# A change to a kernel

A Trainium2 kernel in raw Bass. Each change is traced through the code before it is run; then its result is given, and at the end why.

## The inputs

From the reference program:

~~~python
kernel_name = 'mk_prb_d1_jaxref_r8_a93fec'
_drawn_inputs = setup_inputs
def setup_inputs(seed: int=0):
    np.random.seed(seed)
    _w = jnp.asarray
    def _L0_attn_setup():
        import jax, jax.numpy as jnp
        import numpy as np
        import math
        FEATURE_DIM = 128
        NUM_HEADS = 16
        HEAD_SIZE = FEATURE_DIM // NUM_HEADS
        key = jax.random.key(seed)
        ks = jax.random.split(key, 5)
        B, T, C = (4, 256, FEATURE_DIM)
        scale = 1.0 / math.sqrt(C)
        x = jax.random.normal(ks[0], (B, T, C), dtype=jnp.float32)
        W_qkv = jax.random.uniform(ks[1], (3 * C, C), jnp.float32, -scale, scale)
        b_qkv = jax.random.uniform(ks[2], (3 * C,), jnp.float32, -scale, scale)
        W_out = jax.random.uniform(ks[3], (C, C), jnp.float32, -scale, scale)
        b_out = jax.random.uniform(ks[4], (C,), jnp.float32, -scale, scale)
        return {'x': x, 'W_qkv': W_qkv, 'b_qkv': b_qkv, 'W_out': W_out, 'b_out': b_out}
    _L0_attn_in = _L0_attn_setup()
    def _L0_ffn_setup():
        import jax, jax.numpy as jnp
        import numpy as np
        BLOCK = 16
        _GRID = jnp.array([0.0, 0.5, 1.0, 1.5, 2.0, 3.0, 4.0, 6.0], dtype=jnp.float32)
        _MID = jnp.array([0.25, 0.75, 1.25, 1.75, 2.5, 3.5, 5.0], dtype=jnp.float32)
        def fp4_quant_dequant(x):
            shape = x.shape
            xb = x.reshape(shape[:-1] + (shape[-1] // BLOCK, BLOCK))
            scale = jnp.max(jnp.abs(xb), axis=-1, keepdims=True) / 6.0
            scale = jnp.maximum(scale, jnp.float32(1e-12))
            xn = xb / scale
            idx = jnp.searchsorted(_MID, jnp.abs(xn))
            q = _GRID[idx] * jnp.sign(xn) * scale
            return q.reshape(shape)
        def fp4_linear(x, w):
            xq = fp4_quant_dequant(x)
            wq = fp4_quant_dequant(w)
            return jnp.einsum('bsk,nk->bsn', xq, wq)
        key = jax.random.key(seed)
        k1, k2, k3, k4 = jax.random.split(key, 4)
        H, I = (128, 352)
        x = jax.random.normal(k1, (4, 512, H), dtype=jnp.float32)
        w_gate = jax.random.normal(k2, (I, H), dtype=jnp.float32) * 0.02
        w_up = jax.random.normal(k3, (I, H), dtype=jnp.float32) * 0.02
        w_down = jax.random.normal(k4, (H, I), dtype=jnp.float32) * 0.02
        return {'x': x, 'w_gate': w_gate, 'w_up': w_up, 'w_down': w_down}
    _L0_ffn_in = _L0_ffn_setup()
    _d = {'L0_attn_x': _L0_attn_in['x'], 'L0_attn_W_qkv': _L0_attn_in['W_qkv'], 'L0_attn_b_qkv': _L0_attn_in['b_qkv'], 'L0_attn_W_out': _L0_attn_in['W_out'], 'L0_attn_b_out': _L0_attn_in['b_out'], 'L0_ffn_w_gate': _L0_ffn_in['w_gate'], 'L0_ffn_w_up': _L0_ffn_in['w_up'], 'L0_ffn_w_down': _L0_ffn_in['w_down']}
    _x0 = _d['L0_attn_x']
    _d['L0_attn_x'] = jax.random.normal(jax.random.fold_in(jax.random.key(seed), 1), (4, 1024, 128), dtype=_x0.dtype)
    del _x0
    return _d
def setup_inputs(seed=0):
    import zlib
    import numpy as np
    out = dict(_drawn_inputs(seed))
    spreads = {}
    factors = {'L0_attn_W_qkv': 3.095,
     'L0_ffn_w_gate': 5.652,
     'L0_ffn_w_up': 5.494,
     'L0_ffn_w_down': 5.517,
     'L0_attn_b_qkv': 3.08}
    for name, (base, spread) in spreads.items():
        noise = np.random.default_rng([zlib.crc32(name.encode()), seed]).standard_normal(out[name].shape)
        drawn = base * np.exp(spread * noise) if base else spread * noise
        out[name] = jnp.asarray(drawn.astype(out[name].dtype))
    for name, factor in factors.items():
        out[name] = (out[name] * factor).astype(out[name].dtype)
    return out
~~~

## The kernel

This version passes the check below. Parts that the changes do not touch are left out, as marked.

~~~python
from contextlib import ExitStack
import concourse.bass as bass
from concourse import mybir
F32 = mybir.dt.float32
BF16 = mybir.dt.bfloat16
I32 = mybir.dt.int32
ALU = mybir.AluOpType
ACT = mybir.ActivationFunctionType
AX_X = mybir.AxisListType.X
P = 128
B, T, C = 4, 1024, 128
H, HS = 16, 8
FF = 352
BLOCK = 16
TILES = B * T // P
BT = T // P
CT = 4
CW = CT * P
CHUNKS = TILES // CT
HG = 4
GB = H // HG
GROUPS = B * GB
FT = [(0, 128), (128, 128), (256, 96)]
EPS = 1e-5
SCALE = HS ** -0.5
QPART = [0, 0, 1, 1, 0, 2]
KPART = [0, 1, 0, 1, 2, 0]
NPAIR = len(QPART)
PARTS = 3
KROWS = NPAIR * HS
MROWS = 3
SROWS = KROWS + MROWS
HALF_Q = 16
ORDER = (1, 3, 0, 2)
STEPS = 2 * BT
LEAD = 12
LATE = STEPS - LEAD + 1
LATE_ORDER = (1, 0, 3, 2)
UNITS = {5: 1, 6: 1, 7: 1, 8: 2, 9: 2, 10: 1, 11: 1, 12: 1, 13: 1, 14: 1, 15: 1}
PSLOTS = 4
STACK_DMAS = 4
HB = CT * FF // BLOCK
WSTEPS, XSTEPS, HSTEPS = 9, 9, 7
FIRST_JOB, JOBS = 4, 4
ENTRIES = STEPS * HG + JOBS
def wait(eng, sem, value):
    if not (isinstance(value, int) and value <= 0):
        eng.wait_ge(sem, value)
def entry(s, j):
    return s * HG + j + max(0, min(s - FIRST_JOB, JOBS))
def build(nc, x, wqkv, bqk_in, bv_in, wout, bout, wgate, wup, wdown, out):
    x_t = x.rearrange("b (n p) c -> p (b n) c", p=P)
    out_t = out.rearrange("b (n p) c -> p (b n) c", p=P)
    stacks_dram = nc.dram_tensor("stacks_dram", (2, 2, 2 * GROUPS, KROWS, 2 * CW), BF16).ap()
    o_dram = nc.dram_tensor("o_dram", (GROUPS, P, T), F32).ap()
    rden_dram = nc.dram_tensor("rden_dram", (GROUPS, HG, T), F32).ap()
    rowmax_dram = nc.dram_tensor("rowmax_dram", (2, MROWS, 32, P), BF16).ap()
    with ExitStack() as ctx:
        def sb(name, shape, dt):
            return ctx.enter_context(nc.sbuf_tensor(name, shape, dt))
        def sem(name):
            return ctx.enter_context(nc.semaphore(name))
        bank = [ctx.enter_context(nc.psum_tensor(f"bank{i}", [P, 512], F32)) for i in range(3)]
        mxbank = [ctx.enter_context(nc.psum_tensor(f"mxbank{i}", [P, 1024], F32)) for i in range(2)]
        obank = ctx.enter_context(nc.psum_tensor("obank", [P, 512], F32))
# ... lines 66 to 73 left out
        def carve(of, n, m):
            room = rooms[of]
            at = room[1]
            room[1] += n * m
            assert room[1] <= room[0].shape[1]
            return room[0][:, at:at + n * m].rearrange("p (n m) -> p n m", n=n)
        x_all = sb("x_all", [P, TILES, C], F32)
# ... lines 81 to 93 left out
        spread = sb("spread", [P, P], F32)
        att = carve("h_all", 2, 512)
        arec = carve("h_all", 2, 512)
        res = carve("h_all", CHUNKS, CT * P)
        WN = 6 * P + FF
# ... lines 99 to 128 left out
        o_e = sb("o_e", [P, 2, 512], F32)
# ... lines 130 to 145 left out
        parts_out = [sem(f"parts_out{half}") for half in range(2)]
        gate_up_psum, silu_ready, gated = sem("gate_up_psum"), sem("silu_ready"), sem("gated")
        h_scales, h_scaled, h_binades, h_step = sem("h_scales"), sem("h_scaled"), sem("h_binades"), sem("h_step")
        hq_ready, bias_added, res_ready = sem("hq_ready"), sem("bias_added"), sem("res_ready")
        ones_in, vg_zero = sem("ones_in"), sem("vg_zero")
        stacks_in, max_psum, max_read, max_step = sem("stacks_in"), sem("max_psum"), sem("max_read"), sem("max_step")
        mxT_ready = sem("mxT_ready")
        mrow_ready, mrow_out, qrow_in = sem("mrow_ready"), sem("mrow_out"), sem("qrow_in")
        score_psum, probs_ready, pv_done, o_evac, vg_ready = sem("score_psum"), sem("probs_ready"), sem("pv_done"), sem("o_evac"), sem("vg_ready")
        o_out, den_in, rden_ready, rden_out = sem("o_out"), sem("den_in"), sem("rden_ready"), sem("rden_out")
        oT_in, att_ready, den_psum, proj_psum = [sem(f"oT_in{b}") for b in range(B)], sem("att_ready"), sem("den_psum"), sem("proj_psum")
        last_step, last_ready = sem("last_step"), sem("last_ready")
        out_ready, out_done = sem("out_ready"), sem("out_done")
        def ring(G, e):
            at = e - entry(LATE, 0)
            if G < GROUPS - 1 or at < 0:
                return bank[e % 3]
            if at % 4 == 3:
                return mxbank[1][:, 512:1024]
            return bank[(entry(LATE, 0) + at % 4) % 3]
        def order(G, s):
            return LATE_ORDER if G == GROUPS - 1 and s >= LATE else ORDER
        def blocks(ap):
            return ap.rearrange("p (n k) -> p n k", k=BLOCK)
        def block_scales(dve, src, n, scales, at, done):
            am, sc, r0, rs = (scales[:, i, 0:n] for i in range(4))
            nc.vector.tensor_reduce(am, blocks(src), AX_X, ALU.max, apply_absolute_value=True).then_inc(quant_step, 1)
            dve.wait_ge(quant_step, at + 1)
            nc.vector.tensor_scalar(sc, am, 1.0 / 6.0, 1e-12, ALU.mult, ALU.max).then_inc(quant_step, 1)
            dve.wait_ge(quant_step, at + 2)
            nc.vector.reciprocal(r0, sc).then_inc(quant_step, 1)
            dve.wait_ge(quant_step, at + 3)
            nc.vector.tensor_scalar(rs, r0, 1.0 - 2.0 ** -23, None, ALU.mult).then_inc(done, 1)
        def times_scale(engine, dst, src, scale, n):
            return engine.tensor_tensor(blocks(dst), blocks(src), scale.unsqueeze(2).to_broadcast([P, n, BLOCK]), ALU.mult)
        def binades(a, b):
            return nc.vector.tensor_scalar(b.bitcast(I32), a.bitcast(I32), 0x7F800000, None, ALU.bitwise_and)
        def round_offset(b):
            return nc.vector.tensor_scalar(b, b, 1.0, 1.5 * 2.0 ** 22, ALU.max, ALU.mult)
        def h_chunk(c):
            return h_all[:, bass.ds(c * (CT * FF), CT * FF)]
        block = ctx.enter_context(nc.Block())
        @block.sync
        def _(sp):
            Q = TILES // 4
            sp.dma_start(x_all[:, 0:Q, :], x_t[:, 0:Q, :]).then_inc(x_in[0], 16)
            sp.wait_ge(wpad_ok, 1)
            f2, rows2 = FT[2]
# ... lines 194 to 199 left out
            for i in range(1, 4):
                sp.dma_start(x_all[:, i * Q:(i + 1) * Q, :], x_t[:, i * Q:(i + 1) * Q, :]).then_inc(x_in[1], 16)
            sp.dma_start(wqkvT[:, :, :], wqkv).then_inc(b_in, 16)
            sp.dma_start(bqk[:, :], bqk_in).then_inc(b_in, 16)
# ... lines 204 to 215 left out
            def store_parts(b, half):
                c = b * 2 + half
                for qk, order in enumerate((QPART, KPART)):
                    sp.wait_ge(part3, c * 2 + qk + 1)
                    for j, part in enumerate(order):
                        dst = stacks_dram[qk, half, b * (2 * GB):(b + 1) * (2 * GB), HS * j:HS * (j + 1), :]
                        sp.dma_start(dst, qk_p[:, half, qk, part, :]).then_inc(parts_out[half], 16)
            def load_stacks(G, par):
                for p in range(2):
                    for qk, dst in enumerate((qst, kst)):
                        sp.dma_start(dst[64 * p:64 * p + KROWS, par, :, :, :],
                                     stacks_dram[qk, :, G * 2 + p, :, :].rearrange("h r t -> r h t")).then_inc(stacks_in, 16)
            def max_rows(G, half, par):
                u = G * 2 + half
                sp.wait_ge(mrow_ready, u + 1)
                for j in range(MROWS):
                    dst = rowmax_dram[half, j, :, :].rearrange("n (a t) -> a n t", a=4)
                    sp.dma_start(dst, mrow[:, half, j, :]).then_inc(mrow_out, 16)
                sp.wait_ge(mrow_out, (u + 1) * (MROWS * 16))
                for p in range(2):
                    src = rowmax_dram[half, :, 8 * p:8 * p + 8, :].rearrange("j n t -> j (n t)")
                    sp.dma_start(qst[64 * p + KROWS:64 * p + SROWS, par, half, :, :], src).then_inc(qrow_in, 16)
            def store_sums(G, half):
                sp.wait_ge(o_evac, G * 2 + half + 1)
                sp.dma_start(o_dram[G, :, half * 512:(half + 1) * 512], o_e[:, half, :]).then_inc(o_out, 16)
            def flat(dram, G):
                return dram[G, :, :].rearrange("h (a t) -> (h a) t", t=HG * T // P)
            def load_dens(G, par):
                wait(sp, o_out, (G + 1) * 32)
                src = o_dram[G, HS:P:32, :].rearrange("h (a t) -> h a t", t=HG * T // P)
                sp.dma_start(den[:, par, :], src).then_inc(den_in, 16)
            def store_rdens(G, par):
                sp.wait_ge(rden_ready, G + 1)
                sp.dma_start(flat(rden_dram, G), rden[:, par, :]).then_inc(rden_out, 16)
            def load_batch(b, groups=GB):
                heads, these = groups * HG, slice(b * GB, b * GB + groups)
                src = o_dram[these, :, :].rearrange("g (k r) t -> (g k) r t", r=32)[:, 0:HS, :]
                sp.dma_start(oT[0:heads * HS, b, :], src).then_inc(oT_in[b], 16)
                rd = rden_dram[these, :, :].rearrange("g h t -> (g h) t")
                sp.dma_start(rdenT[0:heads * HS, b, :], rd.unsqueeze(1).to_broadcast([heads, HS, T])).then_inc(oT_in[b], 16)
            def store_result(c):
                sp.wait_ge(out_ready, c + 1)
                sp.dma_start(out_t[:, c * CT:(c + 1) * CT, :],
                             res[:, c, :].rearrange("p (n c) -> p n c", n=CT)).then_inc(out_done, 16)
            def group(G, par, first, last):
                if not last:
                    wait(sp, score_psum, G * ENTRIES)
                    load_stacks(G + 1, 1 - par)
                if not first:
                    store_sums(G - 1, 1)
                if last:
                    sp.wait_ge(rden_out, (GROUPS - GB) * 16)
                    sp.wait_ge(hq_ready, CHUNKS)
                    load_batch(B - 2)
                    load_dens(G - 1, 1 - par)
                max_rows(G, 1, par)
                if not first and not last:
                    load_dens(G - 1, 1 - par)
                if G % GB == GB - 1 and GB < G < GROUPS - 1:
                    b = G // GB - 1
                    sp.wait_ge(rden_out, (b + 1) * (GB * 16))
                    load_batch(b)
                if not last:
                    store_sums(G, 0)
                if not first:
                    store_rdens(G - 1, 1 - par)
                if not last:
                    max_rows(G + 1, 0, 1 - par)
# ... lines 284 to 292 left out
                sp.wait_ge(parts_out[half], B * (2 * NPAIR * 16))
            max_rows(0, 0, 0)
            group(0, 0, True, False)
            for G in range(1, GROUPS):
                group(G, G % 2, False, G == GROUPS - 1)
            sp.wait_ge(rden_out, (GROUPS - 1) * 16)
            load_batch(B - 1, GB - 1)
            for c in range(CHUNKS):
                store_result(c)
            sp.wait_ge(out_done, 16 * CHUNKS)
        @block.gpsimd
        def _(pool):
            nc.gpsimd.memset(w_nat[:, 0:6 * P], 1.0).then_inc(wpad_ok, 1)
            nc.gpsimd.memset(ident[:, :], 0.0).then_inc(ident_z, 1)
            pool.wait_ge(ident_z, 1)
            nc.gpsimd.affine_select(out=ident[:, :], in_=ident[:, :], compare_op=ALU.not_equal, fill=1.0,
                                    base=0, pattern=[[-1, P]], channel_multiplier=1).then_inc(ident_ok, 1)
            nc.gpsimd.memset(v_all[:, :, :, :, HS:HS + 1], 1.0)
            nc.gpsimd.memset(minus_ones[:, :], -1.0)
# ... lines 312 to 320 left out
            def scale_h(c):
                pool.wait_ge(h_scales, c + 1)
                wait(pool, hq_ready, c)
                times_scale(nc.gpsimd, h_a, h_chunk(c), amax_h[:, 3, :], HB).then_inc(h_scaled, 1)
            def round_h(c):
                pool.wait_ge(h_binades, c + 1)
                nc.gpsimd.tensor_tensor(h_a, h_a, h_b, ALU.add).then_inc(h_step, 1)
                pool.wait_ge(h_step, c * 2 + 1)
                nc.gpsimd.tensor_tensor(h_a, h_a, h_b, ALU.subtract).then_inc(h_step, 1)
            def restore_h(c):
                pool.wait_ge(h_step, c * 2 + 2)
                times_scale(nc.gpsimd, hq[:, :, :].rearrange("p n f -> p (n f)"), h_a, amax_h[:, 1, :],
                            HB).then_inc(hq_ready, 1)
            down, downs = slice(6 * P, WN), slice(6 * P // BLOCK, WN // BLOCK)
            def scale_down():
                pool.wait_ge(gated, CHUNKS * CT)
                times_scale(nc.gpsimd, w_a[:, down], w_nat[:, down], amax_w[:, 3, downs], FF // BLOCK).then_inc(w_scaled, 1)
            def round_down():
                pool.wait_ge(w_binades, 1)
                nc.gpsimd.tensor_tensor(w_a[:, down], w_a[:, down], w_b[:, down], ALU.add).then_inc(w_rounded, 1)
                pool.wait_ge(w_rounded, 1)
                nc.gpsimd.tensor_tensor(w_a[:, down], w_a[:, down], w_b[:, down], ALU.subtract).then_inc(w_rounded, 1)
                pool.wait_ge(w_rounded, 2)
                times_scale(nc.gpsimd, w_nat[:, down], w_a[:, down], amax_w[:, 1, downs], FF // BLOCK).then_inc(wd_ready, 1)
            def add_bias(G):
                if G == 0:
                    pool.wait_ge(bias_folded, 1)
                xs = x_all[:, G * 2:G * 2 + 2, :]
                nc.gpsimd.tensor_tensor(xs, xs, bout_b[:, :].unsqueeze(1).to_broadcast([P, 2, P]),
                                        ALU.add).then_inc(bias_added, 1)
            def add_ffn(G):
                pool.wait_ge(probs_ready, G * ENTRIES + entry(FIRST_JOB + JOBS - 1, HG) + 1)
                pool.wait_ge(bias_added, G + 1)
                xs, k = x_all[:, G * 2:G * 2 + 2, :], G % 2 * 2
                nc.gpsimd.tensor_tensor(xs, xs, ffn[:, k:k + 2, :], ALU.add).then_inc(res_ready, 1)
            def group_values(G, par):
                wait(pool, pv_done, (G - 1) * STEPS)
                nc.gpsimd.tensor_copy(v_g[:, par, :, :, 0:HS + 1], v_all[:, G, :, :, :]).then_inc(vg_ready, 1)
# ... lines 359 to 372 left out
            def group(G, par, last):
                if not last:
                    group_values(G + 1, 1 - par)
                max_parts(G, 1)
                add_bias(G)
                if G % 2 == 0 and G < GROUPS - 2:
                    scale_h(G // 2 + 1)
                if G % 2 == 1 and not last:
                    round_h(G // 2 + 1)
                add_ffn(G)
                if not last:
                    max_parts(G + 1, 0)
                if G % 2 == 1 and not last:
                    restore_h(G // 2 + 1)
# ... lines 387 to 398 left out
        def _(dve):
            def statistics(i):
                for k in range(8):
                    s = nc.vector.bn_stats(stats[:, i * 8 + k, :], x_all[:, i * 8 + k, :])
                s.then_inc(stat_step, 1)
# ... lines 404 to 458 left out
            def down_offset():
                down = slice(6 * P, WN)
                dve.wait_ge(w_scaled, 1)
                binades(w_a[:, down], w_b[:, down]).then_inc(wd_binades, 1)
                dve.wait_ge(wd_binades, 1)
                round_offset(w_b[:, down]).then_inc(w_binades, 1)
            def scales_x(c):
                dve.wait_ge(xn_ready, c + 1)
                block_scales(dve, xn[:, c % 2, :], CW // BLOCK, amax, WSTEPS + c * XSTEPS, quant_step)
            xa, xb = q_tmp[:, 0, :], q_tmp[:, 1, :]
            def offset_x(c):
                at = WSTEPS + c * XSTEPS
                dve.wait_ge(quant_step, at + 4)
                times_scale(nc.vector, xa, xn[:, c % 2, :], amax[:, 3, :], CW // BLOCK).then_inc(quant_step, 1)
                dve.wait_ge(quant_step, at + 5)
                binades(xa, xb).then_inc(quant_step, 1)
                dve.wait_ge(quant_step, at + 6)
                round_offset(xb).then_inc(quant_step, 1)
            def round_x(c):
                at = WSTEPS + c * XSTEPS
                dve.wait_ge(quant_step, at + 7)
                nc.vector.tensor_tensor(xa, xa, xb, ALU.add).then_inc(quant_step, 1)
                dve.wait_ge(quant_step, at + 8)
                nc.vector.tensor_tensor(xa, xa, xb, ALU.subtract).then_inc(quant_step, 1)
            def restore_x(c):
                dve.wait_ge(quant_step, WSTEPS + (c + 1) * XSTEPS)
                wait(dve, xqT_psum, c - 1)
                times_scale(nc.vector, xq[:, c % 2, :], xa, amax[:, 1, :], CW // BLOCK).then_inc(xq_ready, 1)
            def remainders(c):
                for qk in range(2):
                    dve.wait_ge(part1, c * 2 + qk + 1)
                    nc.vector.scalar_tensor_tensor(out=qk_r[:, qk, :], in0=(bank[1], obank)[qk][:, :],
                                                   scalar=bqk[:, qk:qk + 1], in1=qk_p[:, c % 2, qk, 0, :],
                                                   op0=ALU.add, op1=ALU.subtract).then_inc(rem1, 1)
            def third_parts(c):
                for qk in range(2):
                    dve.wait_ge(part2, c * 2 + qk + 1)
                    nc.vector.tensor_tensor(qk_p[:, c % 2, qk, 2, :], qk_r[:, qk, :], qk_p[:, c % 2, qk, 1, :],
                                            ALU.subtract).then_inc(part3, 1)
            def gate(c, k):
                at = (c * CT + k) * FF
                dve.wait_ge(silu_ready, c * CT + k + 1)
                nc.vector.tensor_tensor(h_all[:, at:at + FF], silu[:, k, :], mxbank[k % 2][:, 512:512 + FF],
                                        ALU.mult).then_inc(gated, 1)
            HALF = CT * FF // 2
            def h_steps(c):
                return WSTEPS + CHUNKS * XSTEPS + c * HSTEPS
            def amax_part(c, n):
                wait(dve, hq_ready, c)
                src = h_all[:, c * 2 * HALF + n * HALF:c * 2 * HALF + (n + 1) * HALF]
                nc.vector.tensor_reduce(amax_h[:, 0, n * (HB // 2):(n + 1) * (HB // 2)], blocks(src), AX_X, ALU.max,
                                        apply_absolute_value=True).then_inc(quant_step, 1)
            def scale_and_inverse(c):
                am, sc, r0 = (amax_h[:, i, :] for i in range(3))
                dve.wait_ge(quant_step, h_steps(c) + 2)
                nc.vector.tensor_scalar(sc, am, 1.0 / 6.0, 1e-12, ALU.mult, ALU.max).then_inc(quant_step, 1)
                dve.wait_ge(quant_step, h_steps(c) + 3)
                nc.vector.reciprocal(r0, sc).then_inc(quant_step, 1)
            def shrink_inverse(c):
                dve.wait_ge(quant_step, h_steps(c) + 4)
                nc.vector.tensor_scalar(amax_h[:, 3, :], amax_h[:, 2, :], 1.0 - 2.0 ** -23, None,
                                        ALU.mult).then_inc(h_scales, 1)
            def binades_part(c, n):
                dve.wait_ge(h_scaled, c + 1)
                these = slice(n * HALF, (n + 1) * HALF)
                binades(h_a[:, these], h_b[:, these]).then_inc(quant_step, 1)
            def offset_part(c, n):
                dve.wait_ge(quant_step, h_steps(c) + 6 + n)
                these = slice(n * HALF, (n + 1) * HALF)
                s = round_offset(h_b[:, these])
                s.then_inc(quant_step if n == 0 else h_binades, 1)
# ... lines 530 to 572 left out
            def maxima(G, half, lo, hi):
                for n in range(lo, hi):
                    col = (n % 2) * 8 + (n // 2 % 2) * 4 + n // 4
                    dve.wait_ge(max_psum, G * 32 + half * 16 + n + 1)
                    nc.vector.tensor_reduce(mx[:, half, col:col + 1], mxbank[n % 2][:, :], AX_X,
                                            ALU.max).then_inc(max_read, 1)
            def turn_maxima(G, half):
                u = G * 2 + half
                dve.wait_ge(max_read, u * 16 + 16)
                wait(dve, mrow_ready, u - 1)
                nc.vector.transpose(mxT[:, half, :], mx[:, half, :]).then_inc(mxT_ready, 1)
            def reciprocals(G, par):
                dve.wait_ge(den_in, (G + 1) * 16)
                nc.vector.reciprocal(rden[:, par, :], den[:, par, :]).then_inc(rden_ready, 1)
            def group(G, par, first, last):
                maxima(G, 1, 2 * (LEAD - BT), 16)
                turn_maxima(G, 1)
                if last:
                    reciprocals(G - 1, 1 - par)
                if not last:
                    for i in range(4):
                        maxima(G + 1, 0, 2 * i, 2 * i + 1)
                        if G < GROUPS - 2:
                            rounding_share(G, i)
                        maxima(G + 1, 0, 2 * i + 1, 2 * i + 2)
                    maxima(G + 1, 0, 8, 16)
                    if not first:
                        reciprocals(G - 1, 1 - par)
                    turn_maxima(G + 1, 0)
                    maxima(G + 1, 1, 0, 2 * (LEAD - BT))
# ... lines 603 to 608 left out
            dve.wait_ge(bias_psum, 1)
            nc.vector.tensor_tensor(bout_b[:, :], obank[:, 0:P], bout_b[:, :], ALU.add).then_inc(bias_folded, 1)
            maxima(0, 1, 0, 2 * (LEAD - BT))
            for G in range(GROUPS):
                group(G, G % 2, G == 0, G == GROUPS - 1)
            def normalise(b, rows):
                dve.wait_ge(oT_in[b], 32)
                for half in range(2):
                    tok = slice(half * 512, (half + 1) * 512)
                    nc.vector.tensor_tensor(oT[0:rows, b, tok], oT[0:rows, b, tok], rdenT[0:rows, b, tok],
                                            ALU.mult).then_inc(att_ready, 1)
            def normalise_last(half, n):
                tok = slice(n * 256, (n + 1) * 256)
                if n == 0:
                    dve.wait_ge(den_psum, half + 1)
                nc.vector.reciprocal(arec[:, half, tok], mxbank[half][:, 512 + n * 256:512 + (n + 1) * 256]).then_inc(last_step, 1)
                dve.wait_ge(last_step, half * 2 + n + 1)
                nc.vector.tensor_tensor(att[:, half, tok], o_e[:, half, tok], arec[:, half, tok],
                                        ALU.mult).then_inc(last_ready, 1)
            def add_residual(c):
                dve.wait_ge(proj_psum, (c + 1) * CT)
                dve.wait_ge(res_ready, 2 * (c + 1))
                nc.vector.tensor_tensor(res[:, c, :].rearrange("p (n c) -> p n c", n=CT),
                                        mxbank[c % 2][:, 0:512].rearrange("p (n c) -> p n c", n=CT),
                                        x_all[:, c * CT:(c + 1) * CT, :], ALU.add).then_inc(out_ready, 1)
            for b in range(B - 2):
                normalise(b, P)
            for c in range(CHUNKS - 2):
                if c == 2:
                    normalise(B - 2, P)
                if c == CHUNKS - 4:
# ... lines 640 to 648 left out
        def _(act):
            def weights_turned():
                for i in range(6):
                    act.wait_ge(wt_ready, i + 1)
                    f0, rows = FT[i % 3]
                    nc.scalar.activation(wguT[:, i // 3, f0:f0 + rows], mxbank[i % 2][:, 0:rows], ACT.Copy).then_inc(wt_copied, 1)
            def down_turned():
                act.wait_ge(wt_ready, 7)
                for i, (f0, rows) in enumerate(FT):
                    m = nc.scalar.activation(wdT[0:rows, i, :], obank[0:rows, (i + 1) * P:(i + 2) * P], ACT.Copy)
                m.then_inc(wt_copied, 1)
            def deviations(tiles, n):
                act.wait_ge(var_ready, n + 1)
                nc.scalar.activation(std[:, tiles], varE[:, tiles], ACT.Sqrt).then_inc(std_ready, 1)
            def normalised(c):
                act.wait_ge(rstd_ready, 1 if c < 2 else 2)
                wait(act, xnT_psum, c - 1)
                wait(act, xq_ready, c - 1)
                for k in range(CT):
                    t = c * CT + k
                    m = nc.scalar.activation(xn[:, c % 2, k * P:(k + 1) * P], x_all[:, t, :], ACT.Identity,
                                             bias=rstd[:, 4, t:t + 1], scale=rstd[:, 3, t:t + 1])
                m.then_inc(xn_ready, 1)
            def xn_turned(c):
                act.wait_ge(xnT_psum, c + 1)
                wait(act, v_psum, (c - 1) * CT)
                nc.scalar.activation(xnT[:, c % 2, :], bank[0][:, :], ACT.Copy).then_inc(xnT_ready, 1)
            def first_parts(c):
                for qk in range(2):
                    act.wait_ge(qk_psum, c * 2 + qk + 1)
                    wait(act, parts_out[c % 2], c // 2 * (2 * NPAIR * 16))
                    nc.scalar.activation(qk_p[:, c % 2, qk, 0, :], (bank[1], obank)[qk][:, :], ACT.Identity,
                                         bias=bqk[:, qk:qk + 1]).then_inc(part1, 1)
            def values(c):
                b, half = c // 2, c % 2
                act.wait_ge(v_psum, (c + 1) * CT)
                dst = v_all[:, b * GB:(b + 1) * GB, half * CT:(half + 1) * CT, :, 0:HS]
                src = bank[2][:, :].rearrange("p (k g h d) -> p g k h d", g=GB, h=HG, d=HS)
                nc.scalar.activation(dst, src, ACT.Copy).then_inc(v_ready, 1)
            def second_part(c, qk):
                act.wait_ge(rem1, c * 2 + qk + 1)
                nc.scalar.activation(qk_p[:, c % 2, qk, 1, :], qk_r[:, qk, :], ACT.Copy).then_inc(part2, 1)
            def xq_turned(c):
                act.wait_ge(xqT_psum, c + 1)
                wait(act, gate_up_psum, (c - 1) * CT)
                nc.scalar.activation(xqT[:, c % 2, :], bank[2][:, :], ACT.Copy).then_inc(xqT_ready, 1)
            def gate(c, k):
                act.wait_ge(gate_up_psum, c * CT + k + 1)
                wait(act, gated, (c - 1) * CT + k + 1)
                nc.scalar.activation(silu[:, k, :], mxbank[k % 2][:, 0:FF], ACT.Silu).then_inc(silu_ready, 1)
# ... lines 699 to 726 left out
            def exps(G, s):
                for j in range(HG):
                    e = entry(s, j)
                    act.wait_ge(score_psum, G * ENTRIES + (e + 1))
                    if j == 0:
                        wait(act, pv_done, G * STEPS + s - PSLOTS + 1)
                    nc.scalar.activation(probs[:, slot(G, s), order(G, s)[j], :], ring(G, e)[:, :], ACT.Exp,
                                         scale=SCALE).then_inc(probs_ready, 1)
            def ffn_job(G, par, s):
                e, n = entry(s, HG), s - FIRST_JOB
                act.wait_ge(score_psum, G * ENTRIES + (e + 1))
                if n % 2 == 0:
                    nc.scalar.activation(hqT, ring(G, e)[:, 0:3 * P], ACT.Copy).then_inc(probs_ready, 1)
                else:
                    nc.scalar.activation(ffn[:, 2 * par + n // 2, :], ring(G, e)[:, 0:P],
                                         ACT.Copy).then_inc(probs_ready, 1)
            def evacuate(G, half):
                act.wait_ge(pv_done, G * STEPS + (half + 1) * BT)
                wait(act, o_out, (G * 2 + (half if not isinstance(G, int) or G < GROUPS - 1 else 0)) * 16)
                nc.scalar.activation(o_e[:, half, :], obank[:, :], ACT.Copy).then_inc(o_evac, 1)
            def group(G, par, first, last):
                for s in range(STEPS):
                    exps(G, s)
                    if s == 0 and not first:
                        evacuate(G - 1, 1)
                    if s == BT:
                        evacuate(G, 0)
                    if FIRST_JOB <= s < FIRST_JOB + JOBS:
                        ffn_job(G, par, s)
                if last:
                    evacuate(G, 1)
            down_turned()
            group(0, 0, True, False)
            for G in range(1, GROUPS):
                group(G, G % 2, False, G == GROUPS - 1)
        @block.tensor
        def _(pe):
            pe.wait_ge(ident_ok, 1)
            def turn_weights():
                pe.wait_ge(wq_ready, 1)
                for i in range(6):
                    wait(pe, wt_copied, i - 1)
                    rows = FT[i % 3][1]
                    nc.tensor.transpose(mxbank[i % 2][:, 0:rows], w_nat[0:rows, i * P:(i + 1) * P],
                                        ident[0:rows, 0:rows]).then_inc(wt_ready, 1)
                pe.wait_ge(wt_copied, 6)
            def turn_down():
                pe.wait_ge(wd_ready, 1)
                pe.wait_ge(bias_folded, 1)
                for i, (f0, rows) in enumerate(FT):
                    m = nc.tensor.transpose(obank[0:rows, (i + 1) * P:(i + 2) * P],
                                            w_nat[:, 6 * P + f0:6 * P + f0 + rows], ident[:, :])
                m.then_inc(wt_ready, 1)
            def turn_xn(c):
                pe.wait_ge(xn_ready, c + 1)
                wait(pe, xnT_ready, c)
                for k in range(CT):
                    m = nc.tensor.transpose(bank[0][:, k * P:(k + 1) * P], xn[:, c % 2, k * P:(k + 1) * P], ident[:, :])
                m.then_inc(xnT_psum, 1)
            def qkv(c):
                pe.wait_ge(xnT_ready, c + 1)
                for qk in range(2):
                    wait(pe, rem1, (c - 1) * 2 + qk + 1)
                    nc.tensor.matmul((bank[1], obank)[qk][:, :], wqkvT[:, qk, :], xnT[:, c % 2, :],
                                     start=True, stop=True).then_inc(qk_psum, 1)
                wait(pe, xqT_ready, c)
                for k in range(CT):
                    nc.tensor.matmul(bank[2][:, k * P:(k + 1) * P], xnT[:, c % 2, k * P:(k + 1) * P],
                                     wqkvT[:, 2, :], start=True, stop=True).then_inc(v_psum, 1)
            def turn_xq(c):
                pe.wait_ge(xq_ready, c + 1)
                pe.wait_ge(v_ready, c + 1)
                for k in range(CT):
                    m = nc.tensor.transpose(bank[2][:, k * P:(k + 1) * P], xq[:, c % 2, k * P:(k + 1) * P], ident[:, :])
                m.then_inc(xqT_psum, 1)
            def gate_up(c, tiles):
                pe.wait_ge(xqT_ready, c + 1)
                for k in tiles:
                    wait(pe, gated, c * CT + k - 1)
                    nc.tensor.matmul(mxbank[k % 2][:, 0:FF], xqT[:, c % 2, k * P:(k + 1) * P], wguT[:, 0, 0:FF],
                                     start=True, stop=True)
                    nc.tensor.matmul(mxbank[k % 2][:, 512:512 + FF], xqT[:, c % 2, k * P:(k + 1) * P],
                                     wguT[:, 1, 0:FF], start=True, stop=True).then_inc(gate_up_psum, 1)
# ... lines 810 to 821 left out
            def fold_bias():
                pe.wait_ge(bv_spread, 1)
                pe.wait_ge(wout_in, 16 * (1 + HG))
                pe.wait_ge(rem1, 2 * CHUNKS)
                nc.tensor.matmul(obank[:, 0:P], bv_b[:, :], woutT[:, :], start=True, stop=True).then_inc(bias_psum, 1)
            fold_bias()
            def row_scores(G, par, half, step, parts=range(4)):
                for part in parts:
                    n, s = 2 * step + part // 2, part % 2
                    p, i, t = n % 2, n // 2 % 2, n // 4
                    if s == 0:
                        wait(pe, max_read, G * 32 + half * 16 + n - 1)
                    m = nc.tensor.matmul(mxbank[n % 2][:, s * 512:(s + 1) * 512],
                                         qst[64 * p:64 * p + KROWS, par, half, i, t * P:(t + 1) * P],
                                         kst[64 * p:64 * p + KROWS, par, s, i, :], start=True, stop=True)
                    if s == 1:
                        m.then_inc(max_psum, 1)
            def maxima_step(G, par, s, last, parts):
                if s < STEPS - LEAD:
                    row_scores(G, par, 1, s + LEAD - BT, parts)
                elif not last:
                    if s == STEPS - LEAD and parts[0] == 0:
                        pe.wait_ge(stacks_in, (G + 2) * (16 * STACK_DMAS))
                    k = s - (STEPS - LEAD)
                    row_scores(G + 1, 1 - par, k // BT, k % BT, parts)
            def ring_wait(G, e):
                at = e - entry(LATE, 0)
                if G == GROUPS - 1 and at == 3:
                    pe.wait_ge(max_read, GROUPS * 32)
                elif G == GROUPS - 1 and at > 3:
                    pe.wait_ge(probs_ready, G * ENTRIES + e - 3)
                else:
                    wait(pe, probs_ready, G * ENTRIES + (e - (1, 1, 4)[e] if e < 3 else e - 2))
            def scores(G, par, s, js):
                half, st = s // BT, s % BT
                for j in js:
                    e = entry(s, j)
                    ring_wait(G, e)
                    p, i = order(G, s)[j] % 2, order(G, s)[j] // 2
                    nc.tensor.matmul(ring(G, e)[:, :],
                                     kst[64 * p:64 * p + SROWS, par, st // CT, i, st % CT * P:(st % CT + 1) * P],
                                     qst[64 * p:64 * p + SROWS, par, half, i, :],
                                     start=True, stop=True).then_inc(score_psum, 1)
            def ffn_job(G, par, s, chunks):
                e, n = entry(s, HG), s - FIRST_JOB
                dst = ring(G, e)
                if n == 0:
                    pe.wait_ge(hq_ready, chunks)
                ring_wait(G, e)
                for j, (f0, rows) in enumerate(FT):
                    if n % 2 == 0:
                        m = nc.tensor.transpose(dst[0:rows, j * P:(j + 1) * P],
                                                hq[:, 2 * par + n // 2, f0:f0 + rows], ident[:, :])
                    else:
                        m = nc.tensor.matmul(dst[:, 0:P], hqT[0:rows, j * P:(j + 1) * P], wdT[0:rows, j, :],
                                             start=(j == 0), stop=(j == 2))
                m.then_inc(score_psum, 1)
            def weigh(G, par, s, part, whole=False):
                half, st = s // BT, s % BT
                if part == 0:
                    if s == 0:
                        pe.wait_ge(vg_ready, G + 1)
                    if G == 0 and s == 0:
                        pe.wait_ge(wt_copied, 7)
                    if st == 0:
                        wait(pe, o_evac, G * 2 + half)
                    pe.wait_ge(probs_ready, G * ENTRIES + (entry(s, HG - 1) + 1))
                cols = slice(0, 512) if whole else slice(part * 256, (part + 1) * 256)
                for k in range(HG):
                    m = nc.tensor.matmul(obank[32 * k:32 * k + 32, cols], v_g[:, par, st, k, :],
                                         probs[:, slot(G, s), k, cols], start=(st == 0 and part == 0),
                                         stop=(st == BT - 1), skip_group_check=True)
                if part == 1 or whole:
                    m.then_inc(pv_done, 1)
            def spread_denominators(half):
                pe.wait_ge(spread_ok, 1)
                pe.wait_ge(o_evac, 2 * (GROUPS - 1) + half + 1)
                nc.tensor.matmul(mxbank[half][:, 512:1024], spread[:, :], o_e[:, half, :],
                                 start=True, stop=True).then_inc(den_psum, 1)
            def project(c, tiles=range(CT)):
                b, half = c // 2, c % 2
                last = b == B - 1
                rows = (GB - 1) * HG * HS if last else P
                if tiles[0] == 0:
                    pe.wait_ge(wout_in, 16 * (1 + HG))
                    pe.wait_ge(att_ready, c + 1)
                    if c < 2:
                        pe.wait_ge(max_read, GROUPS * 32)
                    else:
                        pe.wait_ge(out_ready, c - 1)
                for k in tiles:
                    at = half * 512 + k * P
                    dst = mxbank[half][:, k * P:(k + 1) * P]
                    m = nc.tensor.matmul(dst, oT[0:rows, b, at:at + P], woutT[0:rows, :], start=True, stop=not last)
                    if last:
                        if k % 2 == 0:
                            pe.wait_ge(last_ready, half * 2 + k // 2 + 1)
                        m = nc.tensor.matmul(dst, att[:, half, k * P:(k + 1) * P], wout_last[:, :], start=False, stop=True)
                    m.then_inc(proj_psum, 1)
            def project_units(s):
                done = sum(UNITS[t] for t in UNITS if t < s)
                for u in range(done, done + UNITS[s]):
                    project(u // 2, (u % 2 * 2, u % 2 * 2 + 1))
            def late_step(G, par, s):
                if s == BT + 2:
                    spread_denominators(0)
                scores(G, par, s, (0, 1))
                if s % BT == 1:
                    scores(G, par, s, (2, 3))
                    project_units(s)
                    weigh(G, par, s - 1, 0, whole=True)
                else:
                    weigh(G, par, s - 1, 0, whole=True)
                    scores(G, par, s, (2, 3))
                    project_units(s)
            def group(G, par, first, last, chunks):
                for s in range(STEPS):
                    if s % BT == 0:
                        pe.wait_ge(qrow_in, (G * 2 + s // BT + 1) * 32)
                    if last and s >= LATE:
                        late_step(G, par, s)
                    for part in range(0 if last and s >= LATE else 2):
                        for k in (2 * part, 2 * part + 1):
                            maxima_step(G, par, s, last, (k,))
                            scores(G, par, s, (k,))
                        if s % BT == 1:
                            for piece in range(2 * part):
                                weigh(G, par, s - 1, piece)
                        elif s > 0:
                            weigh(G, par, s - 1, part)
                        elif not first:
                            weigh(G - 1, 1 - par, STEPS - 1, part)
                    if FIRST_JOB <= s < FIRST_JOB + JOBS:
                        ffn_job(G, par, s, chunks)
                if last:
                    weigh(G, par, STEPS - 1, 0, whole=True)
                    project(CHUNKS - 2, (2, 3))
            pe.wait_ge(stacks_in, 16 * STACK_DMAS)
            for k in range(LEAD):
                for part in range(4):
                    if k == 0 and part % 2 == 0:
                        pe.wait_ge(gated, CHUNKS * CT - 1 + part // 2)
                    row_scores(0, 0, k // BT, k % BT, (part,))
            turn_down()
            pe.wait_ge(ones_in, 64)
# ... lines 967 to 971 left out
def slot(G, s):
    return s % PSLOTS
def kernel(**inputs):
# ... lines 975 to 980 left out
    def by_parity(v):
        return v.reshape(GB, 2, 2, HS, -1).transpose(0, 2, 3, 1, 4).reshape(P, -1)
# ... lines 983 to 994 left out
    aps = [nc.dram_tensor(f"in_{n}", v.shape, mybir.dt.from_np(v.dtype), kind="ExternalInput").ap() for n, v in arrays.items()]
    aps.append(nc.dram_tensor("out_y", (B, T, C), F32, kind="ExternalOutput").ap())
# ... lines 997 to 1000 left out
~~~

## The check

Each version is built for the chip and then run in the instruction-level simulator with its race detector on. The run must end, and the outputs must be finite and agree with the reference within bounds. A version can fail by a data race, a semaphore race, a deadlock, NaN or inf, wrong values, a read of memory that it has not written, or a refusal by the build. The simulator fills memory that was never written with NaN and refuses most reads of bytes that still belong to an earlier tile. The race detector takes semaphore waits and drains, with what follows from them, as order. Queue order serves between TensorE's matmuls and transposes, except in the row-tile case below; on another engine it does not order a compute instruction's write after an earlier compute instruction's read, whatever the distance. It also counts as data races, when nothing orders them, two engines on one PSUM bank and 32-partition quadrant, reads included; two matmuls from different row tiles of one tiling mode into one bank and quadrant; and two Pool instructions in which different Q7 cores both read or both write the same 16 partitions, the cores being counted from each operand's start partition. A wait on an engine's compute instruction covers its earlier compute instructions. Most reads of SBUF or PSUM bytes last written under another tensor's name are refused, padding included.

## Change 1, to the kernel above

~~~diff
--- before.py
+++ after.py
@@ -152,6 +152,7 @@
         mxT_ready = sem("mxT_ready")
         mrow_ready, mrow_out, qrow_in = sem("mrow_ready"), sem("mrow_out"), sem("qrow_in")
         score_psum, probs_ready, pv_done, o_evac, vg_ready = sem("score_psum"), sem("probs_ready"), sem("pv_done"), sem("o_evac"), sem("vg_ready")
+        pv_first, tail_evac = sem("pv_first"), sem("tail_evac")
         o_out, den_in, rden_ready, rden_out = sem("o_out"), sem("den_in"), sem("rden_ready"), sem("rden_out")
         oT_in, att_ready, den_psum, proj_psum = [sem(f"oT_in{b}") for b in range(B)], sem("att_ready"), sem("den_psum"), sem("proj_psum")
         last_step, last_ready = sem("last_step"), sem("last_ready")
@@ -163,6 +164,10 @@
             if at % 4 == 3:
                 return mxbank[1][:, 512:1024]
             return bank[(entry(LATE, 0) + at % 4) % 3]
+        def dens(half, n):
+            if half == 0:
+                return mxbank[0][:, 512 + n * 256:512 + (n + 1) * 256]
+            return (bank[0][:, 0:256], bank[1][:, 0:256])[n]
         def order(G, s):
             return LATE_ORDER if G == GROUPS - 1 and s >= LATE else ORDER
         def blocks(ap):
@@ -254,6 +259,12 @@
                 rd = rden_dram[these, :, :].rearrange("g h t -> (g h) t")
                 sp.dma_start(rdenT[0:heads * HS, b, :], rd.unsqueeze(1).to_broadcast([heads, HS, T])).then_inc(oT_in[b], 16)
             def store_result(c):
+                if c == CHUNKS - 1:
+                    for n in range(2):
+                        sp.wait_ge(out_ready, c + n + 1)
+                        sp.dma_start(out_t[:, c * CT + 2 * n:c * CT + 2 * n + 2, :],
+                                     res[:, c, n * 2 * P:(n + 1) * 2 * P].rearrange("p (n c) -> p n c", n=2)).then_inc(out_done, 16)
+                    return
                 sp.wait_ge(out_ready, c + 1)
                 sp.dma_start(out_t[:, c * CT:(c + 1) * CT, :],
                              res[:, c, :].rearrange("p (n c) -> p n c", n=CT)).then_inc(out_done, 16)
@@ -299,7 +310,7 @@
             load_batch(B - 1, GB - 1)
             for c in range(CHUNKS):
                 store_result(c)
-            sp.wait_ge(out_done, 16 * CHUNKS)
+            sp.wait_ge(out_done, 16 * (CHUNKS + 1))
         @block.gpsimd
         def _(pool):
             nc.gpsimd.memset(w_nat[:, 0:6 * P], 1.0).then_inc(wpad_ok, 1)
@@ -619,15 +630,21 @@
                                             ALU.mult).then_inc(att_ready, 1)
             def normalise_last(half, n):
                 tok = slice(n * 256, (n + 1) * 256)
-                if n == 0:
-                    dve.wait_ge(den_psum, half + 1)
-                nc.vector.reciprocal(arec[:, half, tok], mxbank[half][:, 512 + n * 256:512 + (n + 1) * 256]).then_inc(last_step, 1)
+                dve.wait_ge(den_psum, half * 2 + n + 1)
+                nc.vector.reciprocal(arec[:, half, tok], dens(half, n)).then_inc(last_step, 1)
                 dve.wait_ge(last_step, half * 2 + n + 1)
                 nc.vector.tensor_tensor(att[:, half, tok], o_e[:, half, tok], arec[:, half, tok],
                                         ALU.mult).then_inc(last_ready, 1)
             def add_residual(c):
+                dve.wait_ge(res_ready, 2 * (c + 1))
+                if c == CHUNKS - 1:
+                    for n in range(2):
+                        dve.wait_ge(proj_psum, c * CT + 2 * (n + 1))
+                        nc.vector.tensor_tensor(res[:, c, n * 2 * P:(n + 1) * 2 * P].rearrange("p (n c) -> p n c", n=2),
+                                                mxbank[1][:, n * 2 * P:(n + 1) * 2 * P].rearrange("p (n c) -> p n c", n=2),
+                                                x_all[:, c * CT + 2 * n:c * CT + 2 * n + 2, :], ALU.add).then_inc(out_ready, 1)
+                    return
                 dve.wait_ge(proj_psum, (c + 1) * CT)
-                dve.wait_ge(res_ready, 2 * (c + 1))
                 nc.vector.tensor_tensor(res[:, c, :].rearrange("p (n c) -> p n c", n=CT),
                                         mxbank[c % 2][:, 0:512].rearrange("p (n c) -> p n c", n=CT),
                                         x_all[:, c * CT:(c + 1) * CT, :], ALU.add).then_inc(out_ready, 1)
@@ -749,12 +766,19 @@
                     exps(G, s)
                     if s == 0 and not first:
                         evacuate(G - 1, 1)
-                    if s == BT:
+                    if s == (BT + 1 if last else BT):
                         evacuate(G, 0)
                     if FIRST_JOB <= s < FIRST_JOB + JOBS:
                         ffn_job(G, par, s)
                 if last:
-                    evacuate(G, 1)
+                    wait(act, o_out, 2 * G * 16)
+                    for n in range(2):
+                        if n == 0:
+                            act.wait_ge(pv_first, 1)
+                        else:
+                            act.wait_ge(pv_done, GROUPS * STEPS)
+                        cols = slice(n * 256, (n + 1) * 256)
+                        nc.scalar.activation(o_e[:, 1, cols], obank[:, cols], ACT.Copy).then_inc(tail_evac, 1)
             down_turned()
             group(0, 0, True, False)
             for G in range(1, GROUPS):
@@ -893,11 +917,17 @@
                                          stop=(st == BT - 1), skip_group_check=True)
                 if part == 1 or whole:
                     m.then_inc(pv_done, 1)
+                elif G == GROUPS - 1 and s == STEPS - 1:
+                    m.then_inc(pv_first, 1)
             def spread_denominators(half):
                 pe.wait_ge(spread_ok, 1)
-                pe.wait_ge(o_evac, 2 * (GROUPS - 1) + half + 1)
-                nc.tensor.matmul(mxbank[half][:, 512:1024], spread[:, :], o_e[:, half, :],
-                                 start=True, stop=True).then_inc(den_psum, 1)
+                if half == 0:
+                    pe.wait_ge(o_evac, 2 * (GROUPS - 1) + 1)
+                for n in range(2):
+                    if half == 1:
+                        pe.wait_ge(tail_evac, n + 1)
+                    nc.tensor.matmul(dens(half, n), spread[:, :], o_e[:, half, n * 256:(n + 1) * 256],
+                                     start=True, stop=True).then_inc(den_psum, 1)
             def project(c, tiles=range(CT)):
                 b, half = c // 2, c % 2
                 last = b == B - 1
@@ -923,17 +953,22 @@
                 for u in range(done, done + UNITS[s]):
                     project(u // 2, (u % 2 * 2, u % 2 * 2 + 1))
             def late_step(G, par, s):
-                if s == BT + 2:
+                if s == BT + 3:
                     spread_denominators(0)
                 scores(G, par, s, (0, 1))
-                if s % BT == 1:
+                if s == LATE:
                     scores(G, par, s, (2, 3))
                     project_units(s)
-                    weigh(G, par, s - 1, 0, whole=True)
-                else:
-                    weigh(G, par, s - 1, 0, whole=True)
+                elif s % BT == 2:
                     scores(G, par, s, (2, 3))
                     project_units(s)
+                    weigh(G, par, s - 2, 0, whole=True)
+                else:
+                    weigh(G, par, s - 2, 0, whole=True)
+                    scores(G, par, s, (2, 3))
+                    project_units(s)
+                if s == STEPS - 1:
+                    weigh(G, par, s - 1, 0, whole=True)
             def group(G, par, first, last, chunks):
                 for s in range(STEPS):
                     if s % BT == 0:
@@ -954,7 +989,8 @@
                     if FIRST_JOB <= s < FIRST_JOB + JOBS:
                         ffn_job(G, par, s, chunks)
                 if last:
-                    weigh(G, par, STEPS - 1, 0, whole=True)
+                    for part in range(2):
+                        weigh(G, par, STEPS - 1, part)
                     project(CHUNKS - 2, (2, 3))
             pe.wait_ge(stacks_in, 16 * STACK_DMAS)
             for k in range(LEAD):
~~~

### Trace

1. Hunks in order.
 - New semaphores `pv_first` and `tail_evac`.
 - New `dens(half, n)`: half 0 names the two 256-column halves of `mxbank[0][:, 512:1024]`; half 1 names `bank[0][:, 0:256]` and `bank[1][:, 0:256]`.
 - `store_result(7)` becomes two DMAs, gated on `out_ready` 8 and 9; the final `out_done` wait becomes 16 * 9.
 - `normalise_last` waits `den_psum` at `half * 2 + n + 1` for each n.
 - `add_residual(7)` becomes two ops on `mxbank[1]`; the `res_ready` wait moves first.
 - Scalar engine: `evacuate(15, 0)` moves to step 9; `evacuate(15, 1)` becomes two copies of `obank` column halves, behind `pv_first` and `pv_done`, incrementing `tail_evac`.
 - `weigh` increments `pv_first` after part 0 of step 15 of group 15.
 - `spread_denominators` becomes two matmuls per half.
 - `late_step` weighs `s - 2`; half 0 of the spread moves to step 11; the last weigh is in two parts.

2. Constants: STEPS 16, BT 8, LATE 5, GROUPS 16, CHUNKS 8, PSLOTS 4. `entry(5, 0)` is 21, and `entry(s, 0)` is 4s + 4 for s of 8 or more.

3. Is each step of group 15 weighed exactly once? Step 4 runs the ordinary branch and weighs 3. Step 5 takes `if s == LATE` and weighs nothing. Steps 6 to 15 weigh 4 to 13; step 15 then adds 14, and `for part in range(2)` does 15. `pv_done` gets one increment for each, since part 0 without `whole` goes to the `elif`. The total of 256 equals `GROUPS * STEPS`.

4. Could the delayed weigh deadlock over the four `probs` slots? `exps(15, s)` waits for `pv_done` at 240 + s - 3, so for weigh s - 4, which the tensor queue issues at step s - 2. Scores of step s wait for `e - 3`, that is, exps of step s - 1, which need weigh s - 5. Step 9: weigh 7 sits between scores (0,1) and (2,3), and needs only exps(7). Step 15: exps needs weigh 11, issued at step 13. No cycle appears.

5. Does the moved evacuation of half 0 fit? At step 9 the scalar engine finishes exps(9), then `evacuate(15, 0)` waits for `pv_done` 248, reached by weigh 7 at step 9. At step 10 the branch `s % BT == 2` issues scores first (they need exps(9), ahead of the evacuation on the scalar queue), then weigh 8 waits for `o_evac` 31. Thus `obank` sees no matmul between weigh 7 and that copy. `wait(act, o_out, (G * 2 + 0) * 16)` is unchanged. Closed by `wait(pe, o_evac, G * 2 + half)`.

6. Half 0 of the spread, at step 11, waits for `o_evac` 31, already met. Two matmuls with `start=True` write columns 512:768 and 768:1024 of `mxbank[0]`, which is one 2 KiB bank. Neither accumulates onto the other, so the second's clearing of bits harms no value.

7. Can the vector engine read the first half while the second matmul writes? `normalise_last(0, 0)` now waits only for `den_psum` 1, the increment of the first matmul; the old code waited for one matmul covering all 512 columns. The second matmul writes the same bank over all quadrants. Whether an earlier vector wait covers it depends on where `normalise_last(0, 0)` is called, and that call is left out (lines 640 to 648). `add_residual(3)` waits for `proj_psum` 16, whose last matmul is unit 7 at step 10, ahead of the spread at step 11, so that wait would not cover it. A call after `add_residual(4)`, which waits for 20, would be covered. A likely race, not certain from the printed lines.

8. Half 1 targets `bank[0]` and `bank[1]`. Step 15 entries are 64 to 67, so `at` is 43 to 46: the ring gives `mxbank[1]` upper, `bank[0]`, `bank[1]`, `bank[2]`. The scalar engine reads those in exps(15). Weigh 15 part 0 waits for `probs_ready` of `entry(15, 3) + 1`, so later tensor writes there follow those reads. The two halves lie in different banks, so a reciprocal of n = 0 does not meet the matmul of n = 1.

9. Now the tail evacuation. The tensor queue issues `weigh(15, par, 15, 0)`: four matmuls into `obank[32k:32k+32, 0:256]`, the last with `m.then_inc(pv_first, 1)`. It then issues `weigh(15, par, 15, 1)`: four matmuls into `obank[32k:32k+32, 256:512]`. Part 1 executes no wait, because every wait of `weigh` stands under `if part == 0`.

10. The scalar engine, for n = 0, executes `act.wait_ge(pv_first, 1)` and then `nc.scalar.activation(o_e[:, 1, cols], obank[:, cols], ACT.Copy)` with columns 0:256. `obank` is `[P, 512]` F32, 2048 bytes a partition, exactly one bank. The copy reads all four quadrants of it; the part 1 matmuls write all four quadrants of it.

11. Does anything order the two? The scalar side waited for `o_out` 480 (sums of earlier groups), exps(15) and `pv_first`; all of that precedes part 1. The tensor side waits for nothing from this copy before part 1; `tail_evac` is waited for only in `spread_denominators(1)`, later on. So nothing orders them. Disjoint columns do not help: the Trainium skill's PSUM page says that two engines on one bank and quadrant collide even at different addresses, that hardware does not arbitrate, and that colliding reads return wrong data.

12. Remaining places. The second copy waits for `pv_done` 256, which covers part 1. `out_ready` reaches 9 and `out_done` 16 * 9, matching nine DMAs. For `add_residual(7)` n = 0 waits for `proj_psum` 30, after tiles 28 and 29, and reads `mxbank[1][:, 0:256]`. If `project(7)` issues tiles 30 and 31 into columns 256:512 of that same bank, the read meets them in the same way; that call is left out, but `proj_psum` 30 does not cover them.

13. Weighing: step 11 is certain on the printed lines, since part 1 directly follows part 0 on the tensor queue with no wait from the scalar engine. Steps 7 and 12 are the same kind of fault. No cycle, unwritten operand or build limit was found ahead of them. The forecast is a data race on a PSUM bank, surest at `obank` between weigh 15 part 1 and the first tail copy.

Verdict before the run: it fails with a data race (chance of passing: 4 in 100).

### Result

The version failed with a data race.

~~~text
PsumBankConflict: PSUM bank conflict (core 0): DVE READ(mxbank0) and the earlier PE WRITE(mxbank0) both use PSUM bank 4, partitions 0-31, and nothing orders them: the earlier instruction is PE instruction #4396 and engine DVE is only synchronized with PE instructions through #4395.
Prior Instruction I-12165 :  PE Matmult out=[dt.float32@mxbank0_set+768:[[1024, 128], [1, 256]]] in=[dt.float32@o_e_set+256:[[1024, 128], [1, 256]], dt.float32@spread_set:[[128, 128], [1, 128]]] start_tensor_calc=True stop_tensor_calc=True tile_size=(128, 128) tile_position=(0, 0)  update:S[den_psum]++1
Current Instruction I-2836 : DVE Reciprocal wait:S[den_psum]>=1 out=[dt.float32@h_all_set+1024:[[11264, 128], [1, 256]]] in=[dt.float32@mxbank0_set+512:[[1024, 128], [1, 256]]]  update:S[last_step]++1
~~~

## Trying a fix

Step 7 found it: `normalise_last(0, 0)` waits for `den_psum` 1, the matmul before PE #4396, which writes bank 4 of `mxbank0`. Half 0 must wait for 2. Step 11 needs both tail copies behind `pv_done` 256; step 12 needs tiles 30 and 31 in another bank: `bank[2]`.

~~~diff
--- before.py
+++ after.py
@@ -153,5 +153,5 @@
         mrow_ready, mrow_out, qrow_in = sem("mrow_ready"), sem("mrow_out"), sem("qrow_in")
         score_psum, probs_ready, pv_done, o_evac, vg_ready = sem("score_psum"), sem("probs_ready"), sem("pv_done"), sem("o_evac"), sem("vg_ready")
-        pv_first, tail_evac = sem("pv_first"), sem("tail_evac")
+        tail_evac = sem("tail_evac")
         o_out, den_in, rden_ready, rden_out = sem("o_out"), sem("den_in"), sem("rden_ready"), sem("rden_out")
         oT_in, att_ready, den_psum, proj_psum = [sem(f"oT_in{b}") for b in range(B)], sem("att_ready"), sem("den_psum"), sem("proj_psum")
@@ -631,5 +631,5 @@
             def normalise_last(half, n):
                 tok = slice(n * 256, (n + 1) * 256)
-                dve.wait_ge(den_psum, half * 2 + n + 1)
+                dve.wait_ge(den_psum, 2 if half == 0 else n + 3)
                 nc.vector.reciprocal(arec[:, half, tok], dens(half, n)).then_inc(last_step, 1)
                 dve.wait_ge(last_step, half * 2 + n + 1)
@@ -642,5 +642,5 @@
                         dve.wait_ge(proj_psum, c * CT + 2 * (n + 1))
                         nc.vector.tensor_tensor(res[:, c, n * 2 * P:(n + 1) * 2 * P].rearrange("p (n c) -> p n c", n=2),
-                                                mxbank[1][:, n * 2 * P:(n + 1) * 2 * P].rearrange("p (n c) -> p n c", n=2),
+                                                (mxbank[1], bank[2])[n][:, 0:2 * P].rearrange("p (n c) -> p n c", n=2),
                                                 x_all[:, c * CT + 2 * n:c * CT + 2 * n + 2, :], ALU.add).then_inc(out_ready, 1)
                     return
@@ -773,9 +773,6 @@
                 if last:
                     wait(act, o_out, 2 * G * 16)
+                    act.wait_ge(pv_done, GROUPS * STEPS)
                     for n in range(2):
-                        if n == 0:
-                            act.wait_ge(pv_first, 1)
-                        else:
-                            act.wait_ge(pv_done, GROUPS * STEPS)
                         cols = slice(n * 256, (n + 1) * 256)
                         nc.scalar.activation(o_e[:, 1, cols], obank[:, cols], ACT.Copy).then_inc(tail_evac, 1)
@@ -918,6 +915,4 @@
                 if part == 1 or whole:
                     m.then_inc(pv_done, 1)
-                elif G == GROUPS - 1 and s == STEPS - 1:
-                    m.then_inc(pv_first, 1)
             def spread_denominators(half):
                 pe.wait_ge(spread_ok, 1)
@@ -943,4 +938,6 @@
                     at = half * 512 + k * P
                     dst = mxbank[half][:, k * P:(k + 1) * P]
+                    if c == CHUNKS - 1 and k > 1:
+                        dst = bank[2][:, (k - 2) * P:(k - 1) * P]
                     m = nc.tensor.matmul(dst, oT[0:rows, b, at:at + P], woutT[0:rows, :], start=True, stop=not last)
                     if last:
~~~

Both half 0 matmuls now precede the reciprocals, weigh 15 precedes both tail copies, and the first final add reads a bank that tiles 30 and 31 leave alone. `bank[2]` was last read in exps(15), for which weigh 15 waits. `den_psum` still ends at 4 and `pv_done` at 256, and no wait closes a cycle. The remaining risk is the left-out calls of `spread_denominators(1)`, `project(7)` and `normalise_last`; it looks small. Chance of passing: 88 in 100.

The patched version passed the check.

The run confirms that the three repairs together pass; none was tested alone, and the patched version was not run on a chip. The patch cures the fault and keeps the split tail. It gives up two overlaps: the first reciprocal with the second half 0 matmul, and the first tail copy with part 1 of weigh 15. Both of those splits on the tensor queue now release no reader early. "Step 11 needs" is too strong: part 1 could instead wait for `tail_evac` 1. So are "Half 0 must wait for 2", since its two matmuls could instead write two banks, and "step 12 needs", since the first final add could instead wait for `proj_psum` 32.

## Why change 1 failed

The Trainium skill's PSUM page decides the case: two engines collide per bank and 32-partition quadrant, whatever the address, so disjoint columns do not separate a read from the next piece's write.

The kernel before the change was protected by one matmul over all 512 columns and one wait, `den_psum` at `half + 1`.

A chip could be harmed too, if the two accesses overlap in time: by that page it raises `PSUM_COLLISION`, and colliding reads mostly get wrong data.

The trace in hindsight. The forecast of a data race was right, but step 13 put another pair first, "surest at `obank`"; the message names the pair of step 7, held there only as "a likely race" because the call is left out. The result settles step 7: no other wait covered the second matmul.

The `obank` pair of steps 9 to 11 follows from printed lines, but no run reported it. The patched version lacks it: the scalar engine waits for `pv_done` 256 before both copies. The `mxbank[1]` pair of step 12 stays likely, since it rests on a left-out call and no run reported it either; the patched version moves tiles 2 and 3 of the last chunk to `bank[2]`.

To carry over. When one PSUM matmul is split so that a reader can start on the first piece, check whether the pieces share a bank and quadrant. If they do, a wait on the first piece's increment alone leaves the read against the next piece's write, unless something else orders the two.
